# Layer 3 tail: sharing the final residual update of the last four chunks between ScalarE and VectorE

A Trainium2 kernel in raw Bass, reviewed for correctness before it was run.

## The reference

~~~python
import numpy as np
import jax
import jax.numpy as jnp
def _softmax(x, axis=-1):
    return jax.nn.softmax(x, axis=axis)
def _gelu(x):
    return jax.nn.gelu(x, approximate=True)
def _silu(x):
    return jax.nn.silu(x)
def _sigmoid(x):
    return jax.nn.sigmoid(x)
def _layernorm(x, axis=-1, eps=1e-05):
    m = jnp.mean(x, axis=axis, keepdims=True)
    v = jnp.var(x, axis=axis, keepdims=True)
    return (x - m) / jnp.sqrt(v + eps)
def _scatter_add(tgt, idx, src, axis=0):
    return tgt.at[idx].add(src)
def _segment_sum(src, seg, n):
    return jax.ops.segment_sum(src, seg, n)
kernel_name = 'mk_adj_preln_d4_adj_r2_c31503'
def setup_inputs(seed: int=0):
    np.random.seed(seed)
    _w = jnp.asarray
    def _rec_inputs():
        import jax
        import jax.numpy as jnp
        _gk = jax.random.key(seed)
        x = -0.000929 + 1 * jax.random.normal(jax.random.fold_in(_gk, 1), (4096, 128), jnp.float32)
        _a = jax.random.bernoulli(jax.random.fold_in(_gk, 2), 0.00195312, (4096, 4096))
        _a = jnp.logical_or(_a, jnp.swapaxes(_a, -1, -2))
        _a = jnp.logical_or(_a, jnp.eye(4096, dtype=bool))
        _af = _a.astype(jnp.float32)
        adj = _af
        return (x, adj)
    x, adj = _rec_inputs()
    def _L0_gnn_setup():
        import jax, jax.numpy as jnp
        import numpy as np
        N, D = (4096, 128)
        EDGE_PROB = 0.005
        COS_EPS = 1e-08
        key = jax.random.key(seed)
        kx, ka = jax.random.split(key)
        x = jax.random.normal(kx, (N, D), dtype=jnp.float32)
        adj = (jax.random.uniform(ka, (N, N)) < EDGE_PROB).astype(jnp.float32)
        return {'t': jnp.float32(0.0), 'x': x, 'adj': adj, 'alpha': jnp.float32(0.5), 'beta': jnp.float32(1.0)}
    _L0_gnn_all = _L0_gnn_setup()
    _L0_gnn_in = {k: v for k, v in _L0_gnn_all.items() if k in ('t', 'alpha', 'beta')}
    del _L0_gnn_all
    def _L1_gnn_setup():
        import jax, jax.numpy as jnp
        import numpy as np
        N = 4096
        F_IN = 128
        F_OUT = 128
        key = jax.random.key(seed)
        k1, k2, k3, k4, k5 = jax.random.split(key, 5)
        x = jax.random.normal(k1, (N, F_IN), dtype=jnp.float32)
        adj = jax.random.uniform(k2, (N, N), dtype=jnp.float32)
        kernel = jax.random.normal(k3, (F_IN, F_OUT), dtype=jnp.float32) * 0.05
        bias = jax.random.normal(k4, (F_OUT,), dtype=jnp.float32) * 0.05
        beta = jax.random.uniform(k5, (N,), dtype=jnp.float32)
        return {'x': x, 'adj': adj, 'kernel': kernel, 'bias': bias, 'beta': beta}
    _L1_gnn_all = _L1_gnn_setup()
    _L1_gnn_in = {k: v for k, v in _L1_gnn_all.items() if k in ('kernel', 'bias', 'beta')}
    del _L1_gnn_all
    def _L2_gnn_setup():
        import jax, jax.numpy as jnp
        import numpy as np
        N = 8192
        C = 128
        F = 128
        key = jax.random.key(seed)
        k1, k2, k3, k4 = jax.random.split(key, 4)
        X = jax.random.normal(k1, (N, C), dtype=jnp.float32)
        adj = jax.random.uniform(k2, (N, N), dtype=jnp.float32)
        W = jax.random.normal(k3, (C, F), dtype=jnp.float32) * 0.05
        b = jax.random.normal(k4, (F,), dtype=jnp.float32) * 0.05
        return {'X': X, 'adj': adj, 'W': W, 'b': b}
    _L2_gnn_all = _L2_gnn_setup()
    _L2_gnn_in = {k: v for k, v in _L2_gnn_all.items() if k in ('W', 'b')}
    del _L2_gnn_all
    def _L3_gnn_setup():
        import jax, jax.numpy as jnp
        import numpy as np
        EPS = 1e-07
        MAX_TANH = 1.0 - 1e-06
        def _norm(v):
            return jnp.maximum(jnp.linalg.norm(v, axis=-1, keepdims=True), EPS)
        def log_map_zero(y):
            n = _norm(y)
            return jnp.arctanh(jnp.clip(n, 0.0, MAX_TANH)) * y / n
        def exp_map_zero(v):
            n = _norm(v)
            return jnp.tanh(n) * v / n
        def h_add(x, y):
            xy = jnp.sum(x * y, axis=-1, keepdims=True)
            x2 = jnp.sum(x * x, axis=-1, keepdims=True)
            y2 = jnp.sum(y * y, axis=-1, keepdims=True)
            num = (1.0 + 2.0 * xy + y2) * x + (1.0 - x2) * y
            den = 1.0 + 2.0 * xy + x2 * y2
            return num / jnp.maximum(den, EPS)
        def h_mul(x, W):
            return exp_map_zero(log_map_zero(x) @ W)
        key = jax.random.key(seed)
        k1, k2, k3, k4 = jax.random.split(key, 4)
        N, F_IN, F_OUT = (4096, 128, 128)
        x = 0.05 * jax.random.normal(k1, (N, F_IN), dtype=jnp.float32)
        a = (jax.random.uniform(k2, (N, N)) < 0.01).astype(jnp.float32)
        adj = a / jnp.maximum(a.sum(axis=1, keepdims=True), 1.0)
        lim_e = np.sqrt(6.0 / (F_IN + F_IN)) * np.sqrt(2.0)
        lim_l = np.sqrt(6.0 / (2 * F_IN + F_OUT)) * np.sqrt(2.0)
        embed = jax.random.uniform(k3, (F_IN, F_IN), minval=-lim_e, maxval=lim_e, dtype=jnp.float32)
        layer = jax.random.uniform(k4, (2 * F_IN, F_OUT), minval=-lim_l, maxval=lim_l, dtype=jnp.float32)
        embed_bias = jnp.zeros((F_IN,), dtype=jnp.float32)
        layer_bias = jnp.zeros((F_OUT,), dtype=jnp.float32)
        return {'x': x, 'adj': adj, 'embed': embed, 'layer': layer, 'embed_bias': embed_bias, 'layer_bias': layer_bias}
    _L3_gnn_all = _L3_gnn_setup()
    _L3_gnn_in = {k: v for k, v in _L3_gnn_all.items() if k in ('embed', 'layer', 'embed_bias', 'layer_bias')}
    del _L3_gnn_all
    return {'x': x, 'adj': adj, 'L0_gnn_t': _L0_gnn_in['t'], 'L0_gnn_alpha': _L0_gnn_in['alpha'], 'L0_gnn_beta': _L0_gnn_in['beta'], 'L1_gnn_kernel': _L1_gnn_in['kernel'], 'L1_gnn_bias': _L1_gnn_in['bias'], 'L1_gnn_beta': _L1_gnn_in['beta'], 'L2_gnn_W': _L2_gnn_in['W'], 'L2_gnn_b': _L2_gnn_in['b'], 'L3_gnn_embed': _L3_gnn_in['embed'], 'L3_gnn_layer': _L3_gnn_in['layer'], 'L3_gnn_embed_bias': _L3_gnn_in['embed_bias'], 'L3_gnn_layer_bias': _L3_gnn_in['layer_bias']}
def reference(x, adj, L0_gnn_t, L0_gnn_alpha, L0_gnn_beta, L1_gnn_kernel, L1_gnn_bias, L1_gnn_beta, L2_gnn_W, L2_gnn_b, L3_gnn_embed, L3_gnn_layer, L3_gnn_embed_bias, L3_gnn_layer_bias):
    import jax
    import jax.numpy as jnp
    def _L0_gnn_ref(t, x, adj, alpha, beta):
        import jax, jax.numpy as jnp
        import numpy as np
        N, D = (4096, 128)
        EDGE_PROB = 0.005
        COS_EPS = 1e-08
        deg = jnp.clip(adj.sum(axis=1), 1.0)
        dis = deg ** (-0.5)
        adj_norm = dis[:, None] * adj * dis[None, :]
        diffusion = adj_norm @ x - x
        norms = jnp.maximum(jnp.linalg.norm(x, axis=-1), COS_EPS)
        sim = x @ x.T / (norms[:, None] * norms[None, :])
        attn = jax.nn.softmax(beta * sim * adj, axis=1)
        attn = jax.lax.stop_gradient(attn)
        return diffusion + jax.nn.sigmoid(alpha) * (attn @ x - x)
    def _L1_gnn_ref(x, adj, kernel, bias, beta):
        import jax, jax.numpy as jnp
        import numpy as np
        N = 4096
        F_IN = 128
        F_OUT = 128
        inv_deg = 1.0 / (jnp.sum(adj, axis=1) + beta)
        agg = adj @ x + beta[:, None] * x
        out = inv_deg[:, None] * agg @ kernel + bias
        return out
    def _L2_gnn_ref(X, adj, W, b):
        import jax, jax.numpy as jnp
        import numpy as np
        N = 8192
        C = 128
        F = 128
        adj_hat = adj + jnp.eye(adj.shape[0], dtype=adj.dtype)
        d_inv_sqrt = 1.0 / jnp.sqrt(jnp.sum(adj_hat, axis=1))
        adj_norm = adj_hat * d_inv_sqrt[:, None] * d_inv_sqrt[None, :]
        out = adj_norm @ (X @ W) + b
        return jax.nn.relu(out)
    def _L3_gnn_ref(x, adj, embed, layer, embed_bias, layer_bias):
        import jax, jax.numpy as jnp
        import numpy as np
        EPS = 1e-07
        MAX_TANH = 1.0 - 1e-06
        def _norm(v):
            return jnp.maximum(jnp.linalg.norm(v, axis=-1, keepdims=True), EPS)
        def log_map_zero(y):
            n = _norm(y)
            return jnp.arctanh(jnp.clip(n, 0.0, MAX_TANH)) * y / n
        def exp_map_zero(v):
            n = _norm(v)
            return jnp.tanh(n) * v / n
        def h_add(x, y):
            xy = jnp.sum(x * y, axis=-1, keepdims=True)
            x2 = jnp.sum(x * x, axis=-1, keepdims=True)
            y2 = jnp.sum(y * y, axis=-1, keepdims=True)
            num = (1.0 + 2.0 * xy + y2) * x + (1.0 - x2) * y
            den = 1.0 + 2.0 * xy + x2 * y2
            return num / jnp.maximum(den, EPS)
        def h_mul(x, W):
            return exp_map_zero(log_map_zero(x) @ W)
        h = h_mul(x, embed)
        h = h_add(h, embed_bias[None, :])
        neigh = exp_map_zero(adj @ log_map_zero(h))
        out = h_mul(jnp.concatenate((x, neigh), axis=1), layer)
        out = h_add(out, layer_bias[None, :])
        return out
    h = jnp.maximum(_layernorm(x, axis=-1), 0.0)
    x = x + _L0_gnn_ref(L0_gnn_t, h, adj, L0_gnn_alpha, L0_gnn_beta)
    h = jnp.maximum(_layernorm(x, axis=-1), 0.0)
    x = x + _L1_gnn_ref(h, adj, L1_gnn_kernel, L1_gnn_bias, L1_gnn_beta)
    h = jnp.maximum(_layernorm(x, axis=-1), 0.0)
    x = x + _L2_gnn_ref(h, adj, L2_gnn_W, L2_gnn_b)
    h = jnp.maximum(_layernorm(x, axis=-1), 0.0)
    x = x + _L3_gnn_ref(h, adj, L3_gnn_embed, L3_gnn_layer, L3_gnn_embed_bias, L3_gnn_layer_bias)
    return x
_drawn_inputs = setup_inputs
def setup_inputs(seed=0):
    import zlib
    import numpy as np
    out = dict(_drawn_inputs(seed))
    spreads = {'L3_gnn_embed_bias': (0.0, 0.8), 'L3_gnn_layer_bias': (0.0, 0.8)}
    factors = {'L1_gnn_beta': 8.0, 'L3_gnn_embed': 3.164}
    for name, (base, spread) in spreads.items():
        noise = np.random.default_rng([zlib.crc32(name.encode()), seed]).standard_normal(out[name].shape)
        drawn = base * np.exp(spread * noise) if base else spread * noise
        out[name] = jnp.asarray(drawn.astype(out[name].dtype))
    for name, factor in factors.items():
        out[name] = (out[name] * factor).astype(out[name].dtype)
    return out
~~~

## The kernel before

This version passed the check below.

Parts that the change does not touch are left out, as marked.

~~~python
from contextlib import ExitStack
import concourse.bass as bass
from concourse import mybir
F32, F16 = mybir.dt.float32, mybir.dt.float16
U8, U16, F8 = mybir.dt.uint8, mybir.dt.uint16, mybir.dt.float8e4
ALU, ACT = mybir.AluOpType, mybir.ActivationFunctionType
N, D = 4096, 128
P = 128
NB = N // P
NP = NB // 2
BC = 4
NCH = NB // BC
CW = BC * P
HALF = N // 2
NG = 4
GB = NB // NG
RING = 4
PAIRS = NP * NCH
BANKS = 3
DUO_BANKS = 9
CAST_AHEAD = 10
EXTRA_CAST_AT = (40, 72)
SLOTS = 4
UNIT = N // 4
TPU = UNIT // 2 // P
UPC = 4 * BC
SUM_AT = [6, 8, 10, 12, 14]
HD_AT = [7, 9, 11, 13, 15]
LOW_AT = [9, 11, 13, 15]
FILL_AT = [27, 28, 29, 30]
TAIL_AT = [1, 2, 4, 5]
DEGREES_AT = {(4, 8): (0, 4), (6, 8): (4, 7), (7, 4): (7, 8)}
ROOT_AT = {(4, 9): 0, (4, 11): 1, (4, 13): 2, (5, 1): 3, (6, 9): 4, (6, 11): 5, (6, 13): 6,
           (7, 5): 7}
H_SCALE = 4096.0
U_SCALE = 16384.0
W_SCALE = 64.0
B_SCALE = 16.0
A_BYTE = 64.0
A_VALUE = 2.0
E_SHIFT = 10.0
LN_EPS, COS_EPS, EPS = 1e-5, 1e-8, 1e-7
MAX_TANH = 1.0 - 1e-6
QUARTERS = ([(0, q) for q in range(7)] + [(1, q) for q in range(7)] + [(0, 7), (1, 7)]
# ... lines 45 to 53 left out
W_AFTER = (W_0, W_1, [15, 20, 29, 35, 46, 51, 61, 67], [24, 26, 33, 35, 42, 49, 57, 64])
T_AFTER = ((), (), [20, 25, 37, 41, 53, 57, 69, 73], ())
V_AFTER = tuple([t + 1 for t in ts] for ts in T_AFTER)
def program(nc, x_in, adj, alpha, beta, l1_kernel, l1_bias, l1_beta, l2_w, l2_b, embed, layer,
            embed_bias, layer_bias, out):
    ctx = ExitStack()
    with ctx:
        def sb(name, shape, dt=F32):
            return ctx.enter_context(nc.sbuf_tensor(name, shape, dt))
        def sem(name):
            return ctx.enter_context(nc.semaphore(name))
        ds = bass.ds
        adj_t = sb("adj_t", [P, NP, N], U16)
        adj_u8 = adj_t[:, :, :].bitcast(U8).rearrange("p c (i t) -> p c i t", t=2)
        adj_f8 = adj_t[:, :, :].bitcast(F8).rearrange("p c (i t) -> p c i t", t=2)
        x = sb("x", [P, NB, D])
        LO, HI = 0, 1
# ... lines 71 to 88 left out
        hs = ep[:, 0:2 * CW].rearrange("p (b r f) -> p b r f", r=2, f=D)
        v0 = ep[:, 2 * CW:6 * CW].bitcast(F32).rearrange("p (b f) -> p b f", f=D)
        act_junk = ep[:, 6 * CW:8 * CW].bitcast(F32).rearrange("p (b f) -> p b f", f=D)
        tmp = bytes8[:, 0, :].bitcast(F32).rearrange("p (b f) -> p b f", f=D)
        ht = bytes8[:, 1, :].bitcast(F16).rearrange("p (b r i) -> p b r i", b=BC, r=2)
# ... lines 94 to 105 left out
        bias_bc = sb("bias_bc", [P, 4, D])
        l1_bias_bc, l2_b_bc, eb_bc, lb_bc = (bias_bc[:, n, :] for n in range(4))
        scal = sb("scal", [P, 13])
        (alpha_c, beta_c, e_alpha, sig_c, sig_h, x_coef, beta_s, shift_c, y2_embed, y2_layer,
         neg_half, half, ln_first) = (scal[:, n:n + 1] for n in range(13))
        deg_parts = sb("deg_parts", [P, NB, 4])
        cols = sb("cols", [P, 10, NB])
        (deg, dis, inv_deg, beta2, d2, l1b, rs0, nb0, sq_h, norm0) = (
            cols[:, n, :] for n in range(10))
        st = sb("st", [P, GB, 6])
        mv = sb("mv", [P, BC, 2])
        mv0 = sb("mv0", [P, NB, 2])
        small = sb("small", [P, 4, BC])
        rec, ve, rs, nb = (small[:, n, :] for n in range(4))
        PB = 2 * BC
        hyp = att_sb[:, :, :].rearrange("p b f -> p (b f)")[:, 0:26 * PB].rearrange(
            "p (n b) -> p n b", b=PB)
        (n_h, l_h, v_sq, n_v, v_y, a_c, b_c, at_n, at_o, at_t, at_u, at_l, at_w, th_q, th,
         th_a, th_x, x2, a_sq, n_a, n_h2, cat_sq, n_cat, tq, h2_sq, r_a) = (
            hyp[:, n, :] for n in range(26))
        embed16 = att_sb[:, :, :].rearrange("p b f -> p (b f)")[:, 26 * PB:26 * PB + 2 * D].bitcast(
            F16).rearrange("p (r a f) -> p r a f", r=2, a=2)
        ps_s = ctx.enter_context(nc.psum_tensor("ps_s", [P, 4, CW], F32))
        ps_acc = ctx.enter_context(nc.psum_tensor("ps_acc", [P, 2, CW], F32))
        ps_t = ctx.enter_context(nc.psum_tensor("ps_t", [P, 2, CW], F32))
        score_banks = (ps_s[:, 0:2, :], ps_s[:, 2:4, :], ps_t[:, :, :])
        def bank_of(p):
            return p % 2 if p < DUO_BANKS else p % BANKS
        stage4 = stage[:, :, :].rearrange("p a (b n) -> p (a b) n", b=2)
        bytes4 = bytes8[:, :, :].rearrange("p a (b n) -> p (a b) n", b=2)
        def unit_of(n):
            return n // UPC * BC + n % BC, n % UPC // BC
        att_acc = ps_acc[:, :, :].rearrange("p k (b f) -> p (k b) f", b=2)
        w_out = ps_s[:, 0, :].rearrange("p (b f) -> p b f", f=D)
        w_out2 = ps_s[:, :, :].rearrange("p (a r) (b f) -> p a r b f", r=2, f=D)
        prep_out2 = ps_s[:, 2:4, :].rearrange("p a (b r f) -> p (a b) r f", b=2, r=2)
        names = ("params_in stored cast_done ident_ok sig_e col_ok stats_ok "
                 "rstd_ok scale_ok relu_ok hi_ok sq_ok norm_ok split0_ok u_ok ut_ps "
                 "ut_hi_ok ut_ok s_done z_done exp_done ehi_done elo_done e_used acc_free "
                 "pow_in pow_ok hd_sum hd_hi hd_ok agg_done agg_out agg_turned w_done l_stats "
                 "l_rstd l_scale l_relu l_split ht_ps ht_out embed_ok prep_done bias_in hw_out x_done "
                 "h_sq_in n_h_ok v_sq_in n_v_ok h2_sq_in n_h2_ok a_sq_in n_a_ok cat_sq_in "
                 "n_cat_ok tanh_in tanh_out ln_in ln_out h2_ok v_ok v_out split_g loop_in loop_out beta_split beta_in "
                 "x_less x_att").split()
        adj_in = [sem(f"adj_in{n}") for n in range(SLOTS)]
        adj_turned = [sem(f"adj_turned{n}") for n in range(SLOTS)]
        x_loaded = [sem(f"x_loaded{n}") for n in range(NG)]
        (params_in, stored, cast_done, ident_ok, sig_e, col_ok, stats_ok,
         rstd_ok, scale_ok, relu_ok, hi_ok, sq_ok, norm_ok, split0_ok, u_ok, ut_ps,
         ut_hi_ok, ut_ok, s_done, z_done, exp_done, ehi_done, elo_done, e_used, acc_free,
         pow_in, pow_ok, hd_sum, hd_hi, hd_ok, agg_done, agg_out, agg_turned, w_done, l_stats,
         l_rstd, l_scale, l_relu, l_split, ht_ps, ht_out, embed_ok, prep_done, bias_in, hw_out, x_done,
         h_sq_in, n_h_ok, v_sq_in, n_v_ok, h2_sq_in, n_h2_ok, a_sq_in, n_a_ok, cat_sq_in,
         n_cat_ok, tanh_in, tanh_out, ln_in, ln_out, h2_ok, v_ok, v_out, split_g, loop_in, loop_out,
         beta_split,
         beta_in, x_less, x_att) = (
            sem(n) for n in names)
        adj_rows = adj.rearrange("(c p t) n -> p c t n", p=P, t=2)
        x_view = x_in.rearrange("(c p t) f -> p c t f", p=P, t=2)
        out_view = out.rearrange("(c p t) f -> p c t f", p=P, t=2)
        N_PARAMS = 12
        def parts_of(buf):
            return h_c if buf else h_a[:, :, :, 0:D]
        PAIR = slice(0, PB)
        def part_cut(pars):
            return slice(BC * pars[0], BC * (pars[-1] + 1))
        def hd_of(m):
            return hd_f[:, m % 2, :].rearrange("p (b f) -> p b f", f=D)
        def pairs(ap):
            return ap.rearrange("p (c t) f -> p c t f", t=2)
        block = ctx.enter_context(nc.Block())
        @block.sync
        def _(sp):
            for s in (w_done, l_split):
                sp.sem_inc(s, 1)
            for n in range(NG):
                sp.dma_start(x[:, GB * n:GB * (n + 1), :].rearrange("p (c t) f -> p c t f", t=2),
                             x_view[:, GB // 2 * n:GB // 2 * (n + 1), :, :]
                             ).then_inc(x_loaded[n], 16)
            def load_unit(n):
                rows, cq = unit_of(n)
                sp.dma_start(stage4[:, n % SLOTS, :],
                             adj_rows[:, rows // 2, rows % 2, cq * UNIT:(cq + 1) * UNIT]
                             ).then_inc(adj_in[n % SLOTS], 16)
            def turn_unit(n):
                rows, cq = unit_of(n)
                sp.dma_start_transpose(adj_t[:, TPU * cq:TPU * (cq + 1), P * rows:P * (rows + 1)],
                                       bytes4[:, n % SLOTS, :].bitcast(U16)
                                       ).then_inc(adj_turned[n % SLOTS], 16)
            for n in range(SLOTS):
# ... lines 196 to 201 left out
            for m in range(NCH):
                sp.wait_ge(beta_split, m + 1)
                for n in range(2):
                    sp.dma_start_transpose(
                        beta_t[:, BC * m + 2 * n:BC * m + 2 * n + 2, :, :]
                        .rearrange("p k r i -> p (k r) i").bitcast(U16),
                        hs[:, 2 * n:2 * n + 2, :, :].rearrange("p b r f -> p (b r f)")
                        .bitcast(U16)).then_inc(beta_in, 16)
            with sp.Fori(0, NCH) as m:
                sp.wait_ge(x_done, m + 1)
                sp.dma_start(out_view[:, ds(2 * m, 2), :, :], pairs(x[:, ds(BC * m, BC), :])
                             ).then_inc(stored, 16)
            sp.wait_ge(stored, 16 * NCH)
        @block.gpsimd
        def _(pool):
# ... lines 217 to 229 left out
            def power(col, e):
                return g.tensor_tensor(col, col, e.broadcast_to(col.shape), ALU.pow)
            def rstd0(n):
                pool.wait_ge(stats_ok, n + 1)
# ... lines 234 to 337 left out
            roots_of_pair(NCH // 2 - 1)
            def roots_of_part(i, pars, k):
                for par in pars:
                    root(of_chunk(a_sq, par), of_chunk(n_a, par), a_sq_in, n_a_ok,
# ... lines 342 to 351 left out
        def _(act):
            a = nc.scalar
            one = lambda v: v.rearrange("(a n) -> a n", a=1).broadcast_to([P, v.shape[0]])
            for dst, src in ((alpha_c, one(alpha)), (beta_c, one(beta)),
# ... lines 356 to 359 left out
                             (eb_bc, one(embed_bias)), (lb_bc, one(layer_bias))):
                act.dma_start(dst, src).then_inc(params_in, 16)
            act.dma_start(l1b.rearrange("p (c t) -> p c t", t=2),
                          l1_beta.rearrange("(c p t) -> p c t", p=P, t=2)).then_inc(params_in, 16)
            def cast_unit(n):
                rows, cq = unit_of(n)
                act.wait_ge(adj_in[n % SLOTS], (n // SLOTS + 1) * 16)
                if n >= SLOTS:
                    act.wait_ge(adj_turned[n % SLOTS], n // SLOTS * 16)
                a.activation(bytes4[:, n % SLOTS, :], stage4[:, n % SLOTS, :], ACT.Copy,
                             scale=A_BYTE, accum_out=deg_parts[:, rows, cq:cq + 1]
                             ).then_inc(cast_done, 1)
            def relu_quarter(q):
                if q % 2 == 0:
                    act.wait_ge(scale_ok, q + 2)
                for k in range(BC * q, BC * (q + 1)):
                    last = a.activation(h0f[:, k // 2, k % 2, :], x[:, k, :], ACT.Relu,
                                        bias=nb0[:, k:k + 1], scale=rs0[:, k:k + 1])
                last.then_inc(relu_ok, 1)
            def put_ut(q):
                act.wait_ge(ut_ps, q + 1)
                a.activation(u_t[:, HI, CW * q:CW * (q + 1)], ps_t[:, q % 2, :], ACT.Copy
                             ).then_inc(ut_hi_ok, 1)
            def exp_pair(p):
                act.wait_ge(z_done, p + 1)
                if p >= 2:
                    act.wait_ge(elo_done, 2 * (p - 1))
                at = 2 * p % RING
                a.activation(ez[:, at:at + 2, :], score_banks[bank_of(p)], ACT.Exp, scale=beta_s,
                             bias=shift_c).then_inc(exp_done, 1)
            def high_hd(m):
                act.wait_ge(pow_ok, NCH)
                act.wait_ge(hd_sum, m + 1)
                hd = hd_of(m)
                for b in range(BC):
# ... lines 395 to 411 left out
            relu_quarter(5)
            act.wait_ge(params_in, 16 * N_PARAMS)
            a.activation(e_alpha, alpha_c, ACT.Exp, scale=-1.0).then_inc(sig_e, 1)
            cast_unit(5)
            put_ut(2)
# ... lines 417 to 419 left out
            cast_unit(7)
            act.wait_ge(col_ok, 2)
            exp_pair(0)
            relu_quarter(7)
# ... lines 424 to 447 left out
            for p in range(9, PAIRS):
                exp_pair(p)
                for _ in range(2 if p in EXTRA_CAST_AT else 1):
                    if unit == UPC * (NCH - 1):
                        act.wait_ge(x_less, NCH)
                    if unit < UPC * NCH:
                        cast_unit(unit)
# ... lines 455 to 459 left out
            def agg_evac(at, bank):
                act.wait_ge(agg_done, at + 1)
                act.wait_ge(w_done, at + 1)
                a.activation(agg_sb, bank, ACT.Copy,
                             scale=1.0 / (H_SCALE * A_VALUE)).then_inc(agg_out, 1)
            def relu_chunk(m, at):
                act.wait_ge(l_scale, at + 1)
                act.wait_ge(l_split, at + 1)
                for b in range(BC):
                    last = a.activation(hf[:, b, :], x[:, ds(BC * m + b, 1), :]
# ... lines 470 to 472 left out
            def ht_evac(at):
                act.wait_ge(ht_ps, at + 1)
                a.activation(ht.rearrange("p b r i -> p (b r i)"), ps_t[:, 0, :].bitcast(F16),
                             ACT.Copy).then_inc(ht_out, 1)
            def layer0_chunk(m, bank):
                agg_evac(m, bank)
                relu_chunk(m, m)
            act.wait_ge(s_done, PAIRS)
            act.wait_ge(pow_in, 4)
            for m in (0, 1):
                layer0_chunk(m, ps_t[:, m, :])
            with act.Fori(0, NCH // 2 - 1) as i:
                for par in range(2):
                    layer0_chunk(2 * i + 2 + par, ps_acc[:, par, :])
            with act.Fori(0, NCH // 2) as i:
                for par in range(2):
                    relu_chunk(2 * i + par, NCH + 2 * i + par)
            def squares(src, dst, scale=1.0, ready=None, count=0):
                act.drain()
                if ready is not None:
                    act.wait_ge(ready, count)
                for b in range(BC):
                    last = a.activation(act_junk[:, b, :], src(b), ACT.Square, scale=scale,
                                        accum_out=dst(b))
                return last
            def squares_h(m):
                squares(lambda b: hf[:, b, :], lambda b: sq_h[:, ds(BC * m + b, 1)],
                        scale=1.0 / H_SCALE).then_inc(h_sq_in, 1)
            def prep_evac(m, par):
                act.wait_ge(prep_done, m + 1)
                back = 1.0 / (H_SCALE * W_SCALE)
                a.activation(v0[:, BC * par:BC * (par + 1), :], prep_out2[:, :, 0, :], ACT.Copy,
                             scale=back).then_inc(v_out, 1)
                squares(lambda b: prep_out2[:, b, 0, :],
                        lambda b: v_sq[:, BC * par + b:BC * par + b + 1],
                        scale=back).then_inc(v_sq_in, 1)
                a.activation(hw[:, ds(BC * m, BC), :], prep_out2[:, :, 1, :], ACT.Copy,
                             scale=back).then_inc(hw_out, 1)
            def ln_step(k, cut=PAIR):
                act.wait_ge(ln_in, k)
                a.activation(at_l[:, cut], at_u[:, cut], ACT.Ln).then_inc(ln_out, 1)
            def tanh_step(k, src, cut=PAIR):
                act.wait_ge(tanh_in, k)
                a.activation(th[:, cut], src, ACT.Tanh).then_inc(tanh_out, 1)
            def squares_h2(i):
                for par in range(2):
                    squares(lambda b: g_f[:, BC * par + b, :],
                            lambda b: h2_sq[:, BC * par + b:BC * par + b + 1],
                            ready=h2_ok, count=2 * i + par + 1
                            ).then_inc(h2_sq_in, 1)
            agg_evac(2 * NCH, ps_acc[:, 0, :])
# ... lines 524 to 535 left out
                tanh_step(i + 1, n_v)
                agg_evac(2 * NCH + m, ps_acc[:, 0, :])
                squares_h2(i)
                agg_evac(2 * NCH + m + 1, ps_acc[:, 1, :])
                ln_step(2 * i + 2)
                relu_chunk(m, 2 * NCH + m)
                squares_h(m)
                ht_evac(m)
                relu_chunk(m + 1, 2 * NCH + m + 1)
                squares_h(m + 1)
                prep_evac(m, 0)
            i = NCH // 2 - 1
            ht_evac(NCH - 1)
            ln_step(2 * i + 1)
            prep_evac(NCH - 1, 1)
            tanh_step(i + 1, n_v)
            squares_h2(i)
            ln_step(2 * i + 2)
            def layer3_part(i, pars, k):
                banks = (ps_acc[:, 0, :], ps_acc[:, 1, :], ps_t[:, 1, :], ps_t[:, 0, :])
                for par in pars:
                    agg_evac(3 * NCH + 2 * i + par, banks[(2 * i + par) % 4])
                    squares(lambda b: w_out2[:, par, 1, b, :],
                            lambda b: a_sq[:, BC * par + b:BC * par + b + 1],
                            ready=agg_turned, count=2 * i + par + 1
                            ).then_inc(a_sq_in, 1)
                cut = part_cut(pars)
                tanh_step(NCH // 2 + 2 * k + 1, n_a[:, cut], cut)
                a.activation(ln_first, half, ACT.Ln)
                for par in pars:
                    squares(lambda b: v0[:, BC * par + b, :],
                            lambda b: v_sq[:, BC * par + b:BC * par + b + 1],
                            ready=v_ok, count=2 * i + par + 1
                            ).then_inc(v_sq_in, 1)
                ln_step(NCH + k + 1, cut)
                tanh_step(NCH // 2 + 2 * k + 2, n_v[:, cut], cut)
            for i in range(NCH // 2 - 2):
                layer3_part(i, (0, 1), i)
            for n in range(4):
                layer3_part(NCH // 2 - 2 + n // 2, (n % 2,), NCH // 2 - 2 + n)
        @block.vector
        def _(dve):
            v = nc.vector
            def stats0(n):
                dve.wait_ge(x_loaded[n], 16)
                for k in range(GB):
                    v.bn_stats(st[:, k, :], x[:, GB * n + k, :])
                dve.drain()
                for k in range(GB):
                    v.bn_aggr(mv0[:, GB * n + k, :], st[:, k, :])
                dve.drain()
                v.tensor_scalar(rs0[:, GB * n:GB * (n + 1)], mv0[:, GB * n:GB * (n + 1), 1],
                                LN_EPS, None, ALU.add).then_inc(stats_ok, 1)
            def scale0(n):
                g = slice(GB * n, GB * (n + 1))
                dve.wait_ge(rstd_ok, n + 1)
                v.scalar_tensor_tensor(nb0[:, g], mv0[:, g, 0], -H_SCALE, rs0[:, g], ALU.mult,
                                       ALU.mult).then_inc(scale_ok, 1)
                v.tensor_scalar(rs0[:, g], rs0[:, g], H_SCALE, None, ALU.mult
                                ).then_inc(scale_ok, 1)
            def square_h(q):
                dve.wait_ge(relu_ok, q + 1)
                for b in range(BC):
                    k = BC * q + b
                    h = h0f[:, k // 2, k % 2, :]
                    v.scalar_tensor_tensor(u0f[:, k // 2, k % 2, :], h,
                                           1.0 / (H_SCALE * H_SCALE), h, ALU.mult,
                                           ALU.mult, accum_out=sq_h[:, k:k + 1])
            def norm0_in(n):
                g = slice(GB * n, GB * (n + 1))
                dve.drain()
                v.tensor_scalar(norm0[:, g], sq_h[:, g], COS_EPS * COS_EPS,
                                (H_SCALE / U_SCALE) ** 2, ALU.max, ALU.mult).then_inc(sq_ok, 1)
# ... lines 609 to 619 left out
            def x_minus_h(c, blocks):
                v.scalar_tensor_tensor(pairs(x[:, blocks, :]), h0f[:, c, :, :], x_coef,
                                       pairs(x[:, blocks, :]), ALU.mult, ALU.add
                                       ).then_inc(x_less, 1)
            def beta_columns():
# ... lines 625 to 628 left out
                dve.drain()
                v.tensor_scalar(shift_c, shift_c, E_SHIFT, None, ALU.add).then_inc(col_ok, 1)
            def gate_columns():
                dve.wait_ge(sig_e, 1)
                v.tensor_scalar(sig_c, e_alpha, 1.0, None, ALU.add)
                dve.drain()
                v.reciprocal(sig_c, sig_c)
                dve.drain()
                v.tensor_scalar(sig_h, sig_c, 1.0 / H_SCALE, None, ALU.mult)
                v.tensor_scalar(x_coef, sig_c, 1.0, -1.0 / H_SCALE, ALU.add, ALU.mult)
                dve.drain()
            def z_pair(p):
# ... lines 641 to 661 left out
            def att_tail(c, b):
# ... lines 663 to 666 left out
                v.scalar_tensor_tensor(xb, att_sb[:, b, 0:D], rec[:, b:b + 1], xb,
                                       ALU.mult, ALU.add).then_inc(x_att, 1)
            def degrees(first, end):
                cut = slice(BC * first, BC * end)
# ... lines 671 to 781 left out
            v.scalar_tensor_tensor(embed16[:, LO, :, :], embed_top[:, :, :], W_SCALE,
                                   embed16[:, HI, :, :], ALU.mult, ALU.subtract
                                   ).then_inc(embed_ok, 1)
            v.tensor_scalar(d2, deg, 1.0 / A_BYTE, 1.0, ALU.mult, ALU.add).then_inc(pow_in, 1)
            v.scalar_tensor_tensor(inv_deg, deg, 1.0 / A_BYTE, l1b, ALU.mult, ALU.add)
            dve.drain()
# ... lines 788 to 797 left out
            def norm_stats(m):
# ... lines 799 to 804 left out
                dve.drain()
                v.tensor_scalar(ve, mv[:, :, 1], LN_EPS, None, ALU.add).then_inc(l_stats, 1)
            def norm_scale(L, m):
                dve.wait_ge(l_rstd, NCH * L + m + 1)
# ... lines 809 to 826 left out
            def layer0_step(m, first=False):
# ... lines 828 to 839 left out
                if not first:
                    dve.wait_ge(beta_in, 32 * m)
                split(hs, tmp, beta_split)
            layer0_step(0, True)
# ... lines 844 to 853 left out
            def layer1_step(m, par):
# ... lines 855 to 860 left out
                split_h(1, m)
            dve.wait_ge(beta_in, 32 * NCH)
            with dve.Fori(0, NCH // 2) as i:
                for par in range(2):
                    layer1_step(2 * i + par, par)
            def atanh_begin(n, factor, cut=PAIR, between=lambda step: None):
# ... lines 867 to 875 left out
                dve.drain()
                v.tensor_scalar(at_u[:, cut], at_t[:, cut], 1.0, None, ALU.add).then_inc(ln_in, 1)
                between(0)
                dve.drain()
# ... lines 880 to 890 left out
            def atanh_end(dst, k, cut=PAIR):
                dve.wait_ge(ln_out, k)
                v.tensor_tensor(dst[:, cut], at_l[:, cut], at_w[:, cut], ALU.mult)
                dve.drain()
# ... lines 895 to 897 left out
            def dot_with(y, ready, count):
                for par in (0, 1):
# ... lines 900 to 902 left out
                    dve.drain()
            def exp_map_add(scale, y2, at, k_tanh, pars=(0, 1)):
                cut = part_cut(pars)
                dve.wait_ge(n_v_ok, at + pars[-1] + 1)
                v.tensor_tensor(n_v[:, cut], n_v[:, cut], scale[:, cut], ALU.mult)
                dve.drain()
                v.tensor_scalar(n_v[:, cut], n_v[:, cut], EPS, None, ALU.max).then_inc(tanh_in, 1)
                dve.drain()
                v.reciprocal(th_q[:, cut], n_v[:, cut])
                dve.drain()
                v.tensor_tensor(th_q[:, cut], th_q[:, cut], scale[:, cut], ALU.mult)
                dve.drain()
                dve.wait_ge(tanh_out, k_tanh)
                v.tensor_tensor(th_q[:, cut], th_q[:, cut], th[:, cut], ALU.mult)
                dve.drain()
# ... lines 918 to 920 left out
                dve.drain()
                v.tensor_scalar(a_c[:, cut], th_a[:, cut], 1.0, None, ALU.add)
                v.tensor_tensor(x2[:, cut], th_x[:, cut], th_q[:, cut], ALU.mult)
                dve.drain()
                v.scalar_tensor_tensor(b_c[:, cut], x2[:, cut], y2, a_c[:, cut], ALU.mult, ALU.add)
                v.scalar_tensor_tensor(th_q[:, cut], a_c[:, cut], y2, th_q[:, cut], ALU.add,
                                       ALU.mult)
                v.tensor_scalar(x2[:, cut], x2[:, cut], -1.0, 1.0, ALU.mult, ALU.add)
                dve.drain()
                v.tensor_scalar(b_c[:, cut], b_c[:, cut], EPS, None, ALU.max)
                dve.drain()
                v.reciprocal(b_c[:, cut], b_c[:, cut])
                dve.drain()
                v.tensor_tensor(a_c[:, cut], th_q[:, cut], b_c[:, cut], ALU.mult)
                v.tensor_tensor(b_c[:, cut], b_c[:, cut], x2[:, cut], ALU.mult)
                dve.drain()
            def layer2_x(m):
                dve.wait_ge(w_done, 2 * NCH + m + 2)
                for b in range(BC):
                    v.scalar_tensor_tensor(tmp[:, b, :], w_out[:, b, :],
                                           d2[:, ds(BC * m + b, 1)], l2_b_bc, ALU.mult, ALU.add)
                dve.drain()
                xc = x[:, ds(BC * m, BC), :]
                v.scalar_tensor_tensor(xc, tmp, 0.0, xc, ALU.max, ALU.add)
                dve.drain()
                norm_stats(m)
            def embed_begin(i):
                dve.wait_ge(n_h_ok, 2 * i + 2)
                atanh_begin(n_h, 1.0)
                atanh_end(l_h, 2 * i + 1)
                dot_with(eb_bc, v_out, 2 * i)
                exp_map_add(l_h, y2_embed, 2 * i, i + 1)
                for b in range(PB):
                    v.tensor_scalar(g_f[:, b, :], eb_bc, b_c[:, b:b + 1], None, ALU.mult)
                dve.drain()
                for b in range(PB):
                    last = v.scalar_tensor_tensor(g_f[:, b, :], v0[:, b, :], a_c[:, b:b + 1],
                                                  g_f[:, b, :], ALU.mult, ALU.add)
                    if b % BC == BC - 1:
                        last.then_inc(h2_ok, 1)
            def log_begin(i):
                dve.wait_ge(n_h2_ok, 2 * i + 2)
                atanh_begin(n_h2, H_SCALE)
            def log_end(i, par):
                cut = slice(BC * par, BC * (par + 1))
                v.tensor_tensor(g_f[:, cut, :], g_f[:, cut, :], l_h[:, cut].unsqueeze(2)
                                .broadcast_to([P, BC, D]), ALU.mult)
                dve.drain()
                split(parts_of(0)[:, ds(BC * (2 * i + par), BC), :, :], g_f[:, cut, :], split_g)
            for m in range(2):
                layer2_x(m)
                norm_scale(2, m)
                split_h(2, m)
            with dve.Fori(0, NCH // 2 - 1) as i:
                m = 2 * i + 2
                embed_begin(i)
                layer2_x(m)
                log_begin(i)
                norm_scale(2, m)
                atanh_end(l_h, 2 * i + 2)
                split_h(2, m)
                layer2_x(m + 1)
                log_end(i, 0)
                norm_scale(2, m + 1)
                log_end(i, 1)
                split_h(2, m + 1)
            embed_begin(NCH // 2 - 1)
            log_begin(NCH // 2 - 1)
            atanh_end(l_h, NCH)
            log_end(NCH // 2 - 1, 0)
            log_end(NCH // 2 - 1, 1)
            def layer3_part(i, pars, k):
                cut = part_cut(pars)
                blocks = range(BC * pars[0], BC * (pars[-1] + 1))
                dve.wait_ge(n_a_ok, 2 * i + pars[-1] + 1)
                v.tensor_scalar(n_a[:, cut], n_a[:, cut], EPS, None, ALU.max
                                ).then_inc(tanh_in, 1)
                dve.drain()
                v.reciprocal(r_a[:, cut], n_a[:, cut])
                dve.drain()
                dve.wait_ge(tanh_out, NCH // 2 + 2 * k + 1)
                v.tensor_tensor(tq[:, cut], th[:, cut], r_a[:, cut], ALU.mult)
                dve.drain()
                v.tensor_tensor(cat_sq[:, cut], tq[:, cut], a_sq[:, cut], ALU.mult)
                dve.drain()
                v.tensor_tensor(cat_sq[:, cut], cat_sq[:, cut], tq[:, cut], ALU.mult)
                dve.drain()
                v.tensor_tensor(cat_sq[:, cut], cat_sq[:, cut],
                                sq_h[:, ds(PB * i + cut.start, len(blocks))], ALU.add
                                ).then_inc(cat_sq_in, 1)
                dve.wait_ge(w_done, 3 * NCH + 2 * i + pars[-1] + 2)
                for b in blocks:
                    last = v.scalar_tensor_tensor(v0[:, b, :], w_out2[:, b // BC, 0, b % BC, :],
                                                  tq[:, b:b + 1],
                                                  hw[:, ds(PB * i + b, 1), :]
                                                  .rearrange("p a f -> p (a f)"),
                                                  ALU.mult, ALU.add)
                    if b % BC == BC - 1:
                        last.then_inc(v_ok, 1)
                dve.drain()
                dve.wait_ge(n_cat_ok, k + 1)
                dve.wait_ge(v_ok, 2 * i + pars[-1] + 1)
                def dots(step):
                    for par in pars:
                        dot(lb_bc, BC * par + step, g_f[:, BC * par + step, :])
                atanh_begin(n_cat, 1.0, cut, dots)
                atanh_end(l_h, NCH + k + 1, cut)
                exp_map_add(l_h, y2_layer, NCH + 2 * i, NCH // 2 + 2 * k + 2, pars)
                for par in pars:
                    for b in range(BC * par, BC * (par + 1)):
                        xb = x[:, ds(PB * i + b, 1), :].rearrange("p a f -> p (a f)")
                        v.scalar_tensor_tensor(xb, lb_bc, b_c[:, b:b + 1], xb, ALU.mult, ALU.add)
                    dve.drain()
                    for b in range(BC * par, BC * (par + 1)):
                        xb = x[:, ds(PB * i + b, 1), :].rearrange("p a f -> p (a f)")
                        last = v.scalar_tensor_tensor(xb, v0[:, b, :], a_c[:, b:b + 1], xb,
                                                      ALU.mult, ALU.add)
                    last.then_inc(x_done, 1)
            with dve.Fori(0, NCH // 2 - 2) as i:
                layer3_part(i, (0, 1), i)
            for n in range(4):
                layer3_part(NCH // 2 - 2 + n // 2, (n % 2,), NCH // 2 - 2 + n)
        @block.tensor
        def _(pe):
            t = nc.tensor
            pe.wait_ge(ident_ok, 10)
            def turn_u(q):
                pe.wait_ge(u_ok, q + 1)
                if q >= 2:
                    pe.wait_ge(ut_ok, q - 1)
                for k in range(BC * q, BC * (q + 1)):
                    last = t.transpose(ps_t[:, q % 2, P * (k % BC):P * (k % BC + 1)],
                                       u0f[:, k // 2, k % 2, :], ident32)
                last.then_inc(ut_ps, 1)
            def scores(p):
                c = p // NP
                before = [o for o in range(max(0, p - BANKS), p) if bank_of(o) == bank_of(p)]
                if before:
                    pe.wait_ge(exp_done, before[-1] + 1)
                if p < NP:
                    pe.wait_ge(ut_ok, NCH if bank_of(p) == 2 else 2 * (p % NP) // BC + 1)
                for k in (2 * (p % NP), 2 * (p % NP) + 1):
                    for n, (rj, ri) in enumerate(((HI, HI), (HI, LO), (LO, HI))):
                        last = t.matmul(score_banks[bank_of(p)][:, k % 2, :],
                                        u_t[:, rj, P * k:P * (k + 1)],
# ... lines 1066 to 1115 left out
            def aggregate(L, c, q):
# ... lines 1117 to 1140 left out
                if L >= 2 and q == c:
                    pe.wait_ge((loop_in, loop_out)[L - 2], c + 1)
                for k in range(BC * q, BC * (q + 1)):
                    for r in (LO, HI):
# ... lines 1145 to 1158 left out
            def weights(L, m):
# ... lines 1160 to 1171 left out
                else:
# ... lines 1173 to 1176 left out
                    else:
                        pe.wait_ge(v_ok, m - 1)
                    for b in range(BC):
                        last = t.transpose(w_out2[:, m % 2, 1, b, :],
# ... lines 1181 to 1216 left out
_INS = ["x", "adj", "L0_gnn_alpha", "L0_gnn_beta", "L1_gnn_kernel", "L1_gnn_bias", "L1_gnn_beta",
        "L2_gnn_W", "L2_gnn_b", "L3_gnn_embed", "L3_gnn_layer", "L3_gnn_embed_bias",
        "L3_gnn_layer_bias"]
def kernel(**inputs):
# ... lines 1221 to 1225 left out
    for n in _INS:
# ... lines 1227 to 1229 left out
        args.append(nc.dram_tensor(f"in_{n}", v.shape, mybir.dt.from_np(v.dtype),
                                   kind="ExternalInput").ap())
    out = nc.dram_tensor("out_0", (N, D), F32, kind="ExternalOutput").ap()
# ... lines 1233 to 1236 left out
~~~

## The change

The last four layer-3 parts handle one chunk each, so their closing update of `x` sits on the tail of the kernel. The change moves the product `v0 * a_c` to ScalarE, which writes it into the scratch tile `act_junk`, while VectorE adds `lb_bc * b_c` to `x`. VectorE then adds the whole product tile in one `tensor_tensor` and signals `x_done`. Two new semaphores carry the handshake: `a_ok` says that the coefficients are ready and `av_ok` says that the product is ready.

~~~diff
--- before.py
+++ after.py
@@ -144,9 +144,9 @@
                  "ut_hi_ok ut_ok s_done z_done exp_done ehi_done elo_done e_used acc_free "
                  "pow_in pow_ok hd_sum hd_hi hd_ok agg_done agg_out agg_turned w_done l_stats "
                  "l_rstd l_scale l_relu l_split ht_ps ht_out embed_ok prep_done bias_in hw_out x_done "
                  "h_sq_in n_h_ok v_sq_in n_v_ok h2_sq_in n_h2_ok a_sq_in n_a_ok cat_sq_in "
-                 "n_cat_ok tanh_in tanh_out ln_in ln_out h2_ok v_ok v_out split_g loop_in loop_out beta_split beta_in "
+                 "n_cat_ok tanh_in tanh_out ln_in ln_out h2_ok v_ok v_out split_g a_ok av_ok loop_in loop_out beta_split beta_in "
                  "x_less x_att").split()
         adj_in = [sem(f"adj_in{n}") for n in range(SLOTS)]
         adj_turned = [sem(f"adj_turned{n}") for n in range(SLOTS)]
         x_loaded = [sem(f"x_loaded{n}") for n in range(NG)]
@@ -155,9 +155,10 @@
          ut_hi_ok, ut_ok, s_done, z_done, exp_done, ehi_done, elo_done, e_used, acc_free,
          pow_in, pow_ok, hd_sum, hd_hi, hd_ok, agg_done, agg_out, agg_turned, w_done, l_stats,
          l_rstd, l_scale, l_relu, l_split, ht_ps, ht_out, embed_ok, prep_done, bias_in, hw_out, x_done,
          h_sq_in, n_h_ok, v_sq_in, n_v_ok, h2_sq_in, n_h2_ok, a_sq_in, n_a_ok, cat_sq_in,
-         n_cat_ok, tanh_in, tanh_out, ln_in, ln_out, h2_ok, v_ok, v_out, split_g, loop_in, loop_out,
+         n_cat_ok, tanh_in, tanh_out, ln_in, ln_out, h2_ok, v_ok, v_out, split_g, a_ok, av_ok,
+         loop_in, loop_out,
          beta_split,
          beta_in, x_less, x_att) = (
             sem(n) for n in names)
         adj_rows = adj.rearrange("(c p t) n -> p c t n", p=P, t=2)
@@ -568,8 +569,14 @@
                             ready=v_ok, count=2 * i + par + 1
                             ).then_inc(v_sq_in, 1)
                 ln_step(NCH + k + 1, cut)
                 tanh_step(NCH // 2 + 2 * k + 2, n_v[:, cut], cut)
+                if len(pars) == 1:
+                    act.wait_ge(a_ok, k - NCH // 2 + 3)
+                    for b in range(BC):
+                        last = a.activation(act_junk[:, b, :], v0[:, BC * pars[0] + b, :], ACT.Copy,
+                                            scale=a_c[:, BC * pars[0] + b:BC * pars[0] + b + 1])
+                    last.then_inc(av_ok, 1)
             for i in range(NCH // 2 - 2):
                 layer3_part(i, (0, 1), i)
             for n in range(4):
                 layer3_part(NCH // 2 - 2 + n // 2, (n % 2,), NCH // 2 - 2 + n)
@@ -988,8 +995,17 @@
             log_begin(NCH // 2 - 1)
             atanh_end(l_h, NCH)
             log_end(NCH // 2 - 1, 0)
             log_end(NCH // 2 - 1, 1)
+            def part_end(i, par, k):
+                v.drain().then_inc(a_ok, 1)
+                for b in range(BC * par, BC * (par + 1)):
+                    xb = x[:, ds(PB * i + b, 1), :].rearrange("p a f -> p (a f)")
+                    v.scalar_tensor_tensor(xb, lb_bc, b_c[:, b:b + 1], xb, ALU.mult, ALU.add)
+                dve.drain()
+                dve.wait_ge(av_ok, k - NCH // 2 + 3)
+                xc = x[:, ds(PB * i + BC * par, BC), :]
+                v.tensor_tensor(xc, xc, act_junk, ALU.add).then_inc(x_done, 1)
             def layer3_part(i, pars, k):
                 cut = part_cut(pars)
                 blocks = range(BC * pars[0], BC * (pars[-1] + 1))
                 dve.wait_ge(n_a_ok, 2 * i + pars[-1] + 1)
@@ -1025,8 +1041,11 @@
                         dot(lb_bc, BC * par + step, g_f[:, BC * par + step, :])
                 atanh_begin(n_cat, 1.0, cut, dots)
                 atanh_end(l_h, NCH + k + 1, cut)
                 exp_map_add(l_h, y2_layer, NCH + 2 * i, NCH // 2 + 2 * k + 2, pars)
+                if len(pars) == 1:
+                    part_end(i, pars[0], k)
+                    return
                 for par in pars:
                     for b in range(BC * par, BC * (par + 1)):
                         xb = x[:, ds(PB * i + b, 1), :].rearrange("p a f -> p (a f)")
                         v.scalar_tensor_tensor(xb, lb_bc, b_c[:, b:b + 1], xb, ALU.mult, ALU.add)
~~~

## The check

The check is the build for the chip, then a run in the instruction-level simulator with its race detector on. The run must end, and the outputs must be finite and agree with the reference within bounds. The ways it can end:

A. it passes
B. a data race: two accesses to the same memory (SBUF, PSUM or DRAM) that nothing orders, a PSUM bank conflict among them
C. a semaphore race: a wait that different increments can meet, or an increment or clear that is not ordered with a wait and can change what the wait sees
D. deadlock or hang: instructions wait on each other for ever, whether the build finds the cycle, the simulator stops, or the run times out
E. NaN or inf turns up in an output or on the way
F. wrong values: finite, but they differ from the reference by more than the check allows
G. a read of memory that was never written or still holds another tile's data, or an access out of bounds
H. the build refuses the kernel: no space, an operand or instruction that the hardware rules do not allow, or a check of the builder such as low-precision accumulation
I. the chip stops the program with an error

## The review, before the run

**Counts.** `NCH` is 8, so the single-chunk parts have k = 2, 3, 4, 5. Both `a_ok` and `av_ok` are waited at `k - NCH // 2 + 3` = 1, 2, 3, 4. VectorE raises `a_ok` once per part and ScalarE raises `av_ok` once per part. VectorE passes each `av_ok` wait before its next `a_ok`, so no later increment can satisfy an earlier wait. `x_done` still rises once per chunk, to 8. The names string and the unpacking tuple have the new names in the same position.

**Deadlock.** ScalarE waits on `a_ok` only after its second `tanh_step`. That step is all VectorE needs to finish `exp_map_add` and raise `a_ok`. VectorE then waits only for four copies. No cycle.

**`a_c`.** VectorE writes it, drains, and signals with `v.drain().then_inc(a_ok, 1)`. The Trainium skill's PSUM page names a drain as a sound place for a standalone completion signal. The same columns are rewritten two parts later, after `av_ok`. Safe.

**`v0`.** ScalarE has already waited on `v_ok` for this chunk in the square step. The next write to this half is two parts later, after `av_ok`. Safe.

**`x`.** The four `scalar_tensor_tensor` writes are drained before `tensor_tensor(xc, xc, act_junk, ...)`, which covers all four blocks and carries `x_done`. The store waits on `x_done`. Safe.

**Shapes and legality.** `act_junk` is 2·CW 16-bit elements viewed as float32, which gives 512 per partition or [128, 4, 128], the shape of `xc`. A per-partition `scale` pointer is already used by the Relu activations. All 512 columns are written before they are read. The sum is the same up to one rounding of the product.

**`act_junk`, ScalarE against itself.** The Copy reuses bytes that the `v_sq` squares wrote in the same part. The chain `v_sq_in`, `n_v_ok`, `tanh_in`, and then `a_ok`, orders the two. Safe.

**`act_junk`, VectorE read against the next ScalarE write.** This deserves the least trust. In the visible code of the earlier version only ScalarE wrote this tile and nobody read it, so `squares` never needed permission to overwrite it. VectorE now reads it.

Take n = 0 (chunk 4, k = 2). ScalarE raises `av_ok` to 1 and runs straight into part n = 1 (chunk 5). There `agg_evac(3 * NCH + 5, ...)` waits `agg_done` ≥ 30 and `w_done` ≥ 30. VectorE had itself waited for `w_done` ≥ 3·8 + 2·2 + 0 + 2 = 30 before computing chunk 4's `v0`, so that count is long met.

Next, `squares` drains ScalarE, waits `agg_turned` ≥ 6, and writes `a.activation(act_junk[:, b, :], ...)`. `agg_turned` comes from TensorE. In the shown code of `weights`, TensorE's VectorE dependency is `pe.wait_ge(v_ok, m - 1)`, which for m = 5 means `v_ok` ≥ 4. Chunk 3 already supplies that.

So none of these waits follows VectorE's `tensor_tensor` of chunk 4. That instruction's only increment is `x_done`, which SyncE waits on and no shown ScalarE or TensorE line does. `act.drain()` orders ScalarE with itself only. The first later wait that does follow the read is `tanh_in` in the next part's first `tanh_step`, after the first four overwrites.

The intended timing leaves some margin: an evacuation and a TensorE round trip separate `av_ok` from the overwrite. Margin is not order, because the engines are independent streams joined only by semaphores. The same pair recurs for n = 1→2 and 2→3; the last part has no successor. A separate product tile would close it, and so would a ScalarE wait on `x_done` before the next squares.

The values would probably still be right in a run, so the failure to expect is the detector's report of a VectorE read and a ScalarE write with no order between them. What could save it is a TensorE wait on `x_done` in lines not shown, or a detector that only flags accesses overlapping in time.

Chances: A 10%, B 83%, C 1%, D 1%, E 0.5%, F 1.5%, G 1%, H 1.5%, I 0.5%.

Forecast: B

## The result

The version failed with a data race.

~~~text
RaceCondition: Single-core race (core 0)
WRITE(e_parts) without proper synchronization with prior op READ(e_parts) which is DVE instruction #1499, but this WRITE is only synchronized with DVE instructions through #1494.
Prior Instruction I-5269 : DVE TensorTensor wait:S[av_ok]>=1 out=[dt.float32@x_set+2048:[[4096, 128], [1, 512]]] in=[dt.float32@x_set+2048:[[4096, 128], [1, 512]], dt.float32@e_parts_set+1536:[[2048, 128], [1, 512]]] op=AluOpType.add  update:S[x_done]++1
Current Instruction I-2796 : ACT Activation wait:S[agg_turned]>=6 out=[dt.float32@e_parts_set+1536:[[2048, 128], [1, 128]], dt.float32@att_sb_set+148:[[516, 128], [1, 1]]] in=[dt.float32@ps_s_set+1536:[[2048, 128], [1, 128]], 0, 1, 0] func=ActivationFunctionType.Square 
~~~

## The repair

A later version passed the same check. Against the failing version:

~~~diff
--- before.py
+++ after.py
@@ -567,19 +567,19 @@
                     squares(lambda b: v0[:, BC * par + b, :],
                             lambda b: v_sq[:, BC * par + b:BC * par + b + 1],
                             ready=v_ok, count=2 * i + par + 1
                             ).then_inc(v_sq_in, 1)
                 ln_step(NCH + k + 1, cut)
                 tanh_step(NCH // 2 + 2 * k + 2, n_v[:, cut], cut)
                 if len(pars) == 1:
                     act.wait_ge(a_ok, k - NCH // 2 + 3)
                     for b in range(BC):
-                        last = a.activation(act_junk[:, b, :], v0[:, BC * pars[0] + b, :], ACT.Copy,
+                        last = a.activation(tmp[:, b, :], v0[:, BC * pars[0] + b, :], ACT.Copy,
                                             scale=a_c[:, BC * pars[0] + b:BC * pars[0] + b + 1])
                     last.then_inc(av_ok, 1)
             for i in range(NCH // 2 - 2):
                 layer3_part(i, (0, 1), i)
             for n in range(4):
                 layer3_part(NCH // 2 - 2 + n // 2, (n % 2,), NCH // 2 - 2 + n)
         @block.vector
         def _(dve):
             v = nc.vector
@@ -998,19 +998,19 @@
             log_end(NCH // 2 - 1, 1)
             def part_end(i, par, k):
                 v.drain().then_inc(a_ok, 1)
                 for b in range(BC * par, BC * (par + 1)):
                     xb = x[:, ds(PB * i + b, 1), :].rearrange("p a f -> p (a f)")
                     v.scalar_tensor_tensor(xb, lb_bc, b_c[:, b:b + 1], xb, ALU.mult, ALU.add)
                 dve.drain()
                 dve.wait_ge(av_ok, k - NCH // 2 + 3)
                 xc = x[:, ds(PB * i + BC * par, BC), :]
-                v.tensor_tensor(xc, xc, act_junk, ALU.add).then_inc(x_done, 1)
+                v.tensor_tensor(xc, xc, tmp, ALU.add).then_inc(x_done, 1)
             def layer3_part(i, pars, k):
                 cut = part_cut(pars)
                 blocks = range(BC * pars[0], BC * (pars[-1] + 1))
                 dve.wait_ge(n_a_ok, 2 * i + pars[-1] + 1)
                 v.tensor_scalar(n_a[:, cut], n_a[:, cut], EPS, None, ALU.max
                                 ).then_inc(tanh_in, 1)
                 dve.drain()
                 v.reciprocal(r_a[:, cut], n_a[:, cut])
                 dve.drain()
~~~

## Which parts matter

Each of these was run through the same check:

- only the part of the repair at lines 576 to 576 (from `last = a.activation(act_junk[:, b, :], v0[:, BC * pars[0] + b, :], ACT`) of the failing version: failed with a data race, as before
- only the part of the repair at lines 1007 to 1007 (from `v.tensor_tensor(xc, xc, act_junk, ALU.add).then_inc(x_done, 1)`) of the failing version: gave wrong values ("output 0 (4096, 128): relative error 2.180e+00 (under 2e-2 is asked for); farthest at (3744, 109): 18.499435424804688 for 0.7413411140441895")

## Why

**The fault.** In the shown lines of the earlier version `act_junk` is scratch that only ScalarE writes and that nothing reads. The change makes it carry data to VectorE through `v.tensor_tensor(xc, xc, act_junk, ALU.add).then_inc(x_done, 1)`. `av_ok` orders ScalarE's write before that read. Nothing orders the read before ScalarE's next write, the `act_junk[:, b, :]` output inside `squares`.

**The operands identify the trip.** The prior instruction waits `av_ok` ≥ 1, so it is the first single-chunk part (k = 2, chunk 4). Its output starts at `x_set+2048`, and 2048 / 128 is block 16, the first block of chunk 4. Its input at `e_parts_set+1536` is `ep[:, 6 * CW:8 * CW]`: 6·512 = 3072 sixteen-bit elements are 1536 float32, so this is `act_junk`.

The current instruction waits `agg_turned` ≥ 6, which is `2 * i + par + 1` with i = 2 and par = 1: chunk 5. Its accumulator at `att_sb_set+148` is column 18·8 + 4, the `a_sq` slot for block 4. It is the first square of the next part, and it overwrites block 0 of the tile that VectorE reads.

**What ScalarE has waited for by then.** After raising `av_ok` it waits in `agg_evac` for `agg_done` ≥ 30 and `w_done` ≥ 30, then for `agg_turned` ≥ 6. The TensorE wait on VectorE shown in `weights` is `pe.wait_ge(v_ok, m - 1)`, which is `v_ok` ≥ 4 at m = 5 and older than chunk 4's `v0`. The newest shown word from VectorE is therefore `a_ok`, raised before the read.

The tool says the write is synchronised through #1494 and the read is #1499. The gap of five fits the `a_ok` drain followed by four `scalar_tensor_tensor` and the `tensor_tensor`, if the bare drain and the wait take no number. How instructions are numbered is not shown.

**The repair.** Both changed lines are needed, and the part runs separate their roles.
- Line 1007 alone takes VectorE's read off `act_junk`. The run gets past the race and gives wrong values, because ScalarE still puts the product in `act_junk` while VectorE adds old contents of `tmp`. The farthest element, row 3744, lies in c = 14, t = 0, block 28, chunk 7, which is one of the four affected chunks.
- Line 576 alone moves only the product. VectorE still reads `act_junk`, the squares still overwrite it, and the run again fails with a data race. Its message is not printed, so that it is the same pair is inferred.

**Cure, not silence.** With both lines the product lives in `tmp`, which the squares of layer 3 do not touch. The next shown write of `tmp` is the next part's Copy, behind `act.wait_ge(a_ok, ...)`. VectorE raises that `a_ok` with `v.drain()`, which comes after the previous part's `tensor_tensor` in its own program. The existing handshake thus covers both directions, and no new wait is needed. The first Copy is likewise ordered after VectorE's earlier uses of `tmp`, such as `layer2_x`.

**Not settled.** Keeping `act_junk` and adding a ScalarE wait on `x_done` before the next part's squares would follow from the same reasoning; not run. Whether the values of the failing version would have come out right is also not shown.

## On a chip

The fault is real on a chip, since the Trainium skill's page "Trainium Architecture — The Big Picture" says the engines run in parallel and synchronise only through semaphores: if ScalarE got ahead, some blocks of `x` would receive squares in place of the product. An evacuation and a TensorE round trip stand between `av_ok` and the overwrite, so it might seldom or never strike. No run on a chip is shown.

## The review in hindsight

The review named the right buffer, direction and trip. The deciding step was noticing that a tile without readers had gained one: "only ScalarE wrote this tile and nobody read it, so `squares` never needed permission to overwrite it."

It then listed ScalarE's waits between `av_ok` and the next square with their numbers, `agg_done` and `w_done` at 30 and `agg_turned` at 6, and the TensorE wait shown in `weights`, `v_ok` at 4. From the shown lines it concluded that none of them follows VectorE's `tensor_tensor`. The tool names that pair, with the same `av_ok` ≥ 1 and `agg_turned` ≥ 6.

It held back for two things: a TensorE wait on `x_done` in lines not shown, and a detector that might flag only accesses overlapping in time. The message states its ground as missing synchronisation. "A separate product tile would close it" is what the repair does; the other remedy it offered, a wait on `x_done`, was not run.

## What to carry to other kernels

When scratch that one engine only dumps into becomes a handover buffer to another engine, list every later write to it, in loops and helper functions as well as in the new lines. Each of those writes must be ordered after the new read has finished; a semaphore from producer to consumer orders only one direction. One thing to look for is a buffer whose next writer already waits on a signal that the reader raises once its read has finished, as `tmp` has through the drain that raises `a_ok`; the earlier uses of that buffer need the same check. Time in between is not order, and the detector reports a missing order as such.
